# A change to a kernel

A Trainium2 kernel in raw Bass. Each change is traced through the code before it is run; then its result is given, and at the end why.

## The inputs

From the reference program:

~~~python
kernel_name = 'mk_seq_postln_d2_jaxref_r8_a5a202'
~~~

The reference program's inputs, by name, type and shape:

~~~text
L0_attn_x: float32 [1, 2048, 128]
L0_attn_wq: float32 [128, 128]
L0_attn_bq: float32 [128]
L0_attn_wk: float32 [128, 128]
L0_attn_bk: float32 [128]
L0_attn_wv: float32 [128, 128]
L0_attn_bv: float32 [128]
L0_attn_wo: float32 [128, 128]
L0_attn_bo: float32 [128]
L0_ffn_ln_gamma: float32 [128]
L0_ffn_ln_beta: float32 [128]
L0_ffn_router_w: float32 [8, 128]
L0_ffn_gate_up_w: float32 [8, 768, 128]
L0_ffn_down_w: float32 [8, 128, 384]
L0_ffn_shared_gate_up_w: float32 [256, 128]
L0_ffn_shared_down_w: float32 [128, 128]
L1_attn_gamma: float32 [128]
L1_attn_w_qkv: float32 [3072, 128]
L1_attn_w_out: float32 [128, 1024]
L1_ffn_ln1_w: float32 [128]
L1_ffn_ln1_b: float32 [128]
L1_ffn_ln2_w: float32 [128]
L1_ffn_ln2_b: float32 [128]
L1_ffn_conv_w: float32 [128, 1, 3]
L1_ffn_attn_w: float32 [128, 384]
L1_ffn_proj_w: float32 [128, 128]
L1_ffn_router_w: float32 [128, 4]
L1_ffn_expert_wv: float32 [4, 128, 1024]
L1_ffn_expert_proj: float32 [4, 512, 128]
~~~

## The kernel

This version passes the check below. Parts that the changes do not touch are left out, as marked.

~~~python
from contextlib import ExitStack
import concourse.bass as bass
from concourse import mybir
F32 = mybir.dt.float32
BF16 = mybir.dt.bfloat16
I32 = mybir.dt.int32
ALU = mybir.AluOpType
ACT = mybir.ActivationFunctionType
AX = mybir.AxisListType
P = 128
T = 2048
NT = T // P
BLK = 512
NB = T // BLK
TPB = BLK // P
PARTS = ((0, 8), (8, 16))
TABLE_TILES = max(hi - lo for lo, hi in PARTS)
HEADS, HD = 16, 8
NPACK = 4
HPP = HEADS // NPACK
# ... lines 21 to 29 left out
BIG_HEADS, BIG_HD = 8, 128
# ... lines 31 to 35 left out
class Core:
    def __init__(self, nc, stack):
        self.nc, self.used = nc, []
        self.psum = stack.enter_context(nc.psum_tensor("psum", [P, 8, BLK], F32))
    def sb(self, stack, name, shape, dt=F32):
        return stack.enter_context(self.nc.sbuf_tensor(name, shape, dt))
    def sem(self, stack, name):
        self.used.append(self.nc.alloc_semaphore(name))
        return self.used[-1]
# ... lines 45 to 51 left out
class Chain:
    def __init__(self, eng, sem):
        self.eng, self.sem, self.n = eng, sem, 0
    def link(self, ins):
        self.n += 1
        ins.then_inc(self.sem, 1)
    def settle(self):
        self.eng.wait_ge(self.sem, self.n)
S_BANK, S_SLOTS = 4, 3
SUM_BANK, OUT_BANK = 1, 2
AV_BANK = 7
P_SLOTS = 8
LEAD = 10.0
FINISH = 5
TURN_AFTER = 3
# ... lines 67 to 72 stand in the diff
        self.operands = [("k", 0), ("q", order[0])] + [("k", n) for n in range(1, NB)] + [("q", n) for n in order[1:]]
        self.packs = [(qb, p) for qb in order for p in range(NPACK)]
        self.steps = [(P_, kt) for P_, (qb, p) in enumerate(self.packs) for kt in range(self.key_tiles(qb))]
        self.first = {}
        for s, (pk, kt) in enumerate(self.steps):
            self.first.setdefault(pk, s)
        self.first[len(self.packs)] = len(self.steps)
        begin = [0.0]
# ... lines 81 to 83 left out
        for pk in range(len(self.packs)):
            mine = self.scores(pk)
# ... lines 86 to 102 left out
        self.lead = self.lay(ahead)
        self.halves = []
        for u in range(2 * len(self.steps)):
            row = self.items[self.sent(u - 1):self.sent(u)]
            self.halves.append([x for item in row for x in (item, behind.get(item)) if x and x != ("turn", 0)])
        self.last_max = max(u for u, row in enumerate(self.halves) if row)
        self.halves[self.last_max + TURN_AFTER].append(("turn", len(self.packs) - 1))
# ... lines 110 to 116 stand in the diff
        self.number = {}
        for n, item in enumerate(self.ring):
# ... lines 119 to 121 left out
        for item in self.ring:
# ... lines 123 to 129 left out
    def bank(self, entry):
        return S_BANK + self.place_of[entry] % S_SLOTS
    def lay(self, ahead):
        lead = [[] for _ in self.operands]
        left = list(ahead)
        for item in ahead:
# ... lines 136 to 144 stand in the diff
        return self.copies(self.operands.index(("k", c)), 2 * ((2 * self.packs[pk][1] + i) % 2))[0]
    def by_vector(self, s, v):
# ... lines 147 to 152 left out
    def chunks(self, qb):
        return qb + 1 if self.causal else NB
# ... lines 155 to 175 left out
    def first_col(self, s):
        pk, kt = self.steps[s]
        return P * max(0, kt - TPB * self.packs[pk][0]) if self.causal else 0
    def on_diagonal(self, s):
# ... lines 180 to 186 stand in the diff
    NS, NPK, NOP = len(plan.steps), len(plan.packs), len(plan.operands)
# ... lines 188 to 193 stand in the diff
    with ExitStack() as st:
        sem = lambda n: core.sem(st, f"{tag}_{n}")
# ... lines 196 to 198 left out
        OD = sb("OD", [P, NPACK, BLK])
# ... lines 200 to 205 left out
        sums, inverse = (nc.dram_tensor(f"{tag}_{n}", ((NB - 1) * HEADS, BLK), F32, kind="Internal").ap()
# ... lines 207 to 211 left out
        v_ready, v_done, consts_set = sem("v_ready"), sem("v_done"), sem("consts_set")
        bank_zeroed = sem("bank_zeroed")
        max_ready, max_done, mx_ready, row_first, row_ready = (
            sem(n) for n in ("max_ready", "max_done", "mx_ready", "row_first", "row_ready"))
# ... lines 216 to 223 left out
        def wait_slot(eng, n):
            item = plan.ring[n]
            if item[0] == "project":
# ... lines 227 to 232 stand in the diff
            if pk == 0:
                eng.wait_ge(row_first, 1)
            else:
                eng.wait_ge(row_ready, pk)
        def wait_bank(eng, entry):
# ... lines 238 to 245 left out
        def copy_of(s, v):
            which, n = plan.operands[s]
            u = SETS[v // 2][2 * (v % 2)]
            dst = (KS if which == "k" else QS)[:, u:u + 3:2, n * BLK:(n + 1) * BLK]
# ... lines 250 to 258 left out
        def gather_last(eng, p):
            for j in range(HPP):
                h, r = (HPP * p + j) * HD, 32 * j + HD
                eng.dma_start(num[h:h + HD, 1, :], OD[32 * j:32 * j + HD, p, :]).then_inc(gathered[p], 16)
                eng.dma_start(den[h:h + HD, :], OD[r:r + HD, p, :]).then_inc(gathered[p], 16)
        def last_gather(p):
            return 16 * 2 * HPP * (NB if p < NPACK - 1 else NB - 1)
        with nc.Block() as block:
            @block.sync
            def _(sp):
# ... lines 269 to 274 stand in the diff
                    wait_row(sp, pk)
# ... lines 276 to 314 left out
                for p in range(NPACK):
                    sp.wait_ge(shift_in[p], 16 * HPP * NB)
# ... lines 317 to 319 left out
            @block.gpsimd
# ... lines 321 to 326 stand in the diff
                    pool.tensor_copy(rows[:, i, :].rearrange("p (j d) -> p j d", j=HPP),
                                     heads[:, :, HD * i:HD * (i + 1)]).then_inc(consts_set, 1)
                def rotate(s):
                    u = s % 2
                    pool.wait_ge(turned, 2 * (s + 1))
                    pool.tensor_tensor(t1[:, u, :], t1[:, u, :], t2[:, u, :], ALU.add).then_inc(rot, 1)
# ... lines 333 to 336 left out
                def split_low(s):
                    u = s % 2
# ... lines 339 to 345 stand in the diff
                    split_rest(s)
# ... lines 347 to 349 left out
                pool.wait_ge(consts_set, 3)
# ... lines 351 to 380 left out
            def _(pe):
                def slot_of(item):
                    n = plan.number[item]
                    if n >= 2:
                        wait_slot(pe, n - 2)
                    return n % 2
                def project(s, j):
                    which, n = plan.operands[s]
                    if s < 2 and j == 0:
                        pe.wait_ge(*arrived[which])
                    if "x" in arrived and j == 0:
                        pe.wait_ge(*arrived["x"][n])
                    slot = slot_of(("project", s, j))
                    pe.matmul(ps[:, 2 * slot, :], w["w" + which + "r" * j][:, :], src_T[:, n * BLK:(n + 1) * BLK],
                              start=True, stop=True).then_inc(max_ready, 1)
                def values(g):
                    if g == 0:
# ... lines 398 to 408 stand in the diff
                        pe.wait_ge(low, s + 1)
                    if v:
                        wait_copies(pe, s, 2 * v - 1)
# ... lines 412 to 418 stand in the diff
                            mm = pe.matmul(ps[:, 4 + i, :], place[rows, which, t, u, :],
                                           terms[rows, s % 2, t, :], start=(t == 0), stop=(t == TERMS - 1))
                            if t == TERMS - 1 and i % 2:
                                mm.then_inc(place_ready, 1)
                def mask(banks, cols, neg, ready, each):
                    for m in range(2):
                        for half in range(2):
                            rows = slice(HALF * half, HALF * (half + 1))
                            mm = pe.matmul(ps[:, banks[half], cols], core.ident2[rows, m, :], neg[rows, m, :],
# ... lines 428 to 430 left out
                def turn(pk, bank):
# ... lines 432 to 434 left out
                    for qt in range(TPB):
                        mm = pe.matmul(ps[0:TR, bank, qt * P:(qt + 1) * P],
# ... lines 437 to 481 left out
                def product(s, half):
# ... lines 483 to 494 left out
                    for j in range(HPP):
                        e = HPP * s + j
                        mm = pe.matmul(ps[32 * j:32 * j + 2 * HD, AV_BANK, a:b], V[:, kt, HPP * p + j, :],
# ... lines 498 to 501 left out
                def early(k):
# ... lines 503 to 511 left out
                            front.logits(pe, n)
                    if k == front.WHEN["count"]:
# ... lines 514 to 524 stand in the diff
                    mine = plan.lead[s]
                    half = (len(mine) + 1) // 2
                    if s + 2 < NOP:
                        project(s + 2, 0)
                    for item in mine[:1]:
# ... lines 530 to 535 stand in the diff
                    place_set(s, 1)
                    for item in mine[max(1, half):]:
# ... lines 538 to 554 left out
                for i, bank in enumerate((OUT_BANK, SUM_BANK)):
                    mm = pe.matmul(ps[SELF:P, bank, :], rows[:, i, :], OD[:, NPACK - 1, :], start=True, stop=True)
                mm.then_inc(selected, 1)
            @block.scalar
            def _(act):
# ... lines 560 to 567 left out
                def evacuate(s, v):
                    which, dst, src = copy_of(s, v)
# ... lines 570 to 574 left out
                def od_copy(pk):
                    p, k = pk % NPACK, pk // NPACK
                    act.wait_ge(av_done, plan.first[pk + 1])
                    if k:
                        act.wait_ge(gathered[p], 16 * 2 * HPP * k)
                    act.activation(OD[:, p, :], ps[:, AV_BANK, :], ACT.Copy).then_inc(od_done, 1)
# ... lines 581 to 586 stand in the diff
                    if s + 1 < NOP:
                        split_high(s + 1)
                        split_middle(s + 1)
# ... lines 590 to 595 stand in the diff
                    if j == 0 and s >= 2:
                        act.wait_ge(av_done, s - 1)
                    act.activation(probs(HPP * s + j, c, BLK), ps[:, plan.bank(entry), c:BLK],
                                   ACT.Exp, scale=scale).then_inc(exp_done, 1)
# ... lines 600 to 620 left out
            def _(dve):
                def turn(s, j):
# ... lines 623 to 630 left out
                    src, by = ps[:, 2 * (k % 2), :], cs[:, j, n * BLK:(n + 1) * BLK]
# ... lines 632 to 634 left out
                    else:
                        dve.tensor_tensor(t[:, s % 2, :], src, by, ALU.mult).then_inc(turned, 1)
                def evacuate(s, v):
                    which, dst, src = copy_of(s, v)
                    dve.wait_ge(place_ready, NU * s + v + 1)
                    if which == "k":
                        dve.tensor_scalar(dst, src, kbias[:, 0:1], None, ALU.add).then_inc(placed_d, 1)
# ... lines 642 to 650 stand in the diff
                    else:
                        dve.tensor_copy(dst, src).then_inc(v_done, 1)
# ... lines 653 to 677 left out
                def finish_last():
# ... lines 679 to 681 left out
                    dve.wait_ge(finished, NB - 1)
# ... lines 683 to 685 left out
                    front.step(dve.reciprocal(rden[SELF:P, :], ps[SELF:P, SUM_BANK, :]))
                    dve.tensor_tensor(OT[SELF:P, cols], ps[SELF:P, OUT_BANK, :], rden[SELF:P, :], ALU.mult).then_inc(finished, 1)
# ... lines 688 to 698 stand in the diff
                    if s + 2 < NOP:
                        turn(s + 2, 0)
                    for item in mine[:1]:
                        max_item(item)
                    if s + 2 < NOP:
                        turn(s + 2, 1)
# ... lines 705 to 710 stand in the diff
                        max_item(item)
                wait_copies(dve, NOP - 1, NU - 1)
                dve.memset(ps[:, AV_BANK, :], 0.0).then_inc(bank_zeroed, 1)
                for s in range(NS):
                    for item in plan.halves[2 * s] + plan.halves[2 * s + 1]:
                        max_item(item)
# ... lines 717 to 722 stand in the diff
    E, tiles = rank.shape[2], rank.shape[1]
    e_in, e_out, done = act_pair
    m, r, v2, g1, g2 = (small[:, i, :] for i in range(5))
    def wide(v):
# ... lines 727 to 772 left out
    def __init__(self, core, st, tag, gate_up, down):
        self.src = (gate_up, down)
        self.sgu, self.sd = core.sb(st, f"{tag}_sgu", [P, 2 * P]), core.sb(st, f"{tag}_sd", [P, P])
        self.s_in = core.sem(st, f"{tag}_s_in")
    def load(self, sp):
        sp.dma_start(self.sgu[:, :], self.src[0]).then_inc(self.s_in, 16)
        sp.dma_start(self.sd[:, :], self.src[1]).then_inc(self.s_in, 16)
class Dispatch:
    def __init__(self, core, st, tag, E, K):
        self.E, self.K = E, K
        self.parts, at = {}, 0
        for name, n in (("ones", P), ("below", P), ("chain", TABLE_TILES * E), ("totals", E), ("earlier", E * E),
                        ("steps", TABLE_TILES), ("starts", TABLE_TILES * K + E - 1)):
            self.parts[name] = slice(at, at + n)
            at += n
        self.table = core.sb(st, f"{tag}_table", [P, at])
        self.table_in = core.sem(st, f"{tag}_table_in")
# ... lines 790 to 798 left out
    chain, totals = np.zeros((P, TABLE_TILES * E), f), np.zeros((P, E), f)
# ... lines 800 to 809 left out
        self.core, self.X, self.xnT, self.gamma = core, X, xnT, gamma
        sb = lambda n, s: core.sb(st, f"{tag}_{n}", s)
        self.norm = norm_tiles(sb)
        self.half = sb("half", [P, 2, TPB])
# ... lines 814 to 817 left out
        self.n_ready, self.turned, self.h_ready, self.kept = (
            core.sem(st, f"{tag}_{n}") for n in ("n_ready", "turned", "h_ready", "kept"))
    def begin(self, pool):
        pool.memset(self.half[:, 0, :], -0.5).then_inc(self.half_set, 1)
        pool.memset(self.half[:, 1, :], 0.5).then_inc(self.half_set, 1)
        pool.wait_ge(self.half_set, 2)
# ... lines 824 to 868 left out
        chain.link(dve.scalar_tensor_tensor(out=k, in0=root, scalar=float(P) ** 0.5, in1=scales[:, 0, cols],
                                            op0=ALU.mult, op1=ALU.mult))
# ... lines 871 to 875 left out
    def sync(self, sp):
        pass
class LastNorm:
    def __init__(self, core, st, tag, X, acc, out, order):
        self.core, self.X, self.acc, self.out, self.order = core, X, acc, out, order
        sb = lambda n, s: core.sb(st, f"{tag}_{n}", s)
        self.norm = norm_tiles(sb)
        self.half = sb("half", [P, TPB])
        self.half_set, self.var_ready, self.scale_ready, self.done, self.stored = (
            core.sem(st, f"{tag}_{n}") for n in ("half_set", "var_ready", "scale_ready", "done", "stored"))
    def begin(self, pool):
        pool.memset(self.half[:, :], -0.5).then_inc(self.half_set, 1)
        pool.wait_ge(self.half_set, 1)
# ... lines 889 to 897 left out
    def variance(self, dve, chain, g):
        stats, mv, both, scales, shift = self.norm
        cols = slice(g * TPB, (g + 1) * TPB)
        chain.link(dve.tensor_tensor(self.acc[:, cols, :], self.acc[:, cols, :], self.X[:, cols, :], ALU.add))
        chain.settle()
        tile_stats(dve, chain, self.acc, self.norm, range(g * TPB, (g + 1) * TPB))
        dve.tensor_scalar(both[:, 0, cols], mv[:, cols, 1], LN_EPS, None, ALU.add).then_inc(self.var_ready, 1)
    def length(self, dve, chain, g):
        pass
    def normalize(self, dve, chain, g):
        stats, mv, both, scales, shift = self.norm
        dve.wait_ge(self.scale_ready, self.order.index(g) + 1)
        for t in range(g * TPB, (g + 1) * TPB):
            ins = dve.tensor_scalar(self.acc[:, t, :], self.acc[:, t, :], mv[:, t, 0:1], scales[:, 0, t:t + 1],
                                    ALU.subtract, ALU.mult)
        ins.then_inc(self.done, 1)
    def sync(self, sp):
        rows = self.out.rearrange("(t p) c -> p t c", p=P)
        for n, g in enumerate(self.order):
            cols = slice(g * TPB, (g + 1) * TPB)
            sp.wait_ge(self.done, n + 1)
            sp.dma_start(rows[:, cols, :], self.acc[:, cols, :]).then_inc(self.stored, 16)
        sp.wait_ge(self.stored, 16 * NB)
TURN_BANK, NEXT_BANK = 6, 7
# ... lines 922 to 927 left out
        self.order = [g for mine in self.blocks for g in mine]
        self.slots = [K * len(t) + E - 1 for t in self.tiles]
        self.first = [sum(self.slots[:b]) for b in range(len(PARTS) + 1)]
        self.all = self.first[-1]
        self.collect, self.variance, self.length, self.normalize = {}, {}, {}, {}
# ... lines 933 to 942 left out
class Front:
    LOGITS = ((2, 0), (7, 0))
    COUNT = ((3, 0), (7, 0))
    PLACES = ((0, 0), (7, P))
    def __init__(self, core, st, tag, OT, X, acc, w, w_in, table, top2, xg, blank, order, early, weights, NF, room):
        self.core, self.OT, self.X, self.acc, self.w, self.w_in, self.table = core, OT, X, acc, w, w_in, table
        self.top2, self.xg, self.blank, self.order = top2, xg, blank, order
        E, K = self.E, self.K = table.E, table.K
        self.plan = PartPlan(E, K, order)
        self.weights, size = weights, 3 * NF * P
        self.ahead = [room[:, j * size:(j + 1) * size] for j in range(2 * BIG_HEADS * P // size)]
        self.early, self.late = range(early), range(early, NB)
# ... lines 955 to 968 left out
        sem = lambda n: core.sem(st, f"{tag}_{n}")
        sb = lambda n, s, dt=F32: core.sb(st, f"{tag}_{n}", s, dt)
        self.N, self.hT = sb("N", [P, NT, P]), sb("hT", [P, T])
        self.norm = norm_tiles(sb)
        self.half = sb("half", [P, 2, TPB])
# ... lines 974 to 979 left out
        self.pos, self.mine, self.posf = sb("pos", [P, MAXT * E]), sb("mine", [P, K, MAXT, E]), sb("posf", [P, K, MAXT])
        self.posi = sb("posi", [P, K, NT], I32)
        self.passed, self.ownf, self.own = sb("passed", [1, MAXJ, E]), sb("ownf", [1, MAXJ]), sb("own", [1, NP, MAXJ], I32)
        self.bias_added, self.p_ready, self.n_ready, self.n_turned, self.h_ready, self.lg_ready, self.shifted, self.kept = (
            sem(n) for n in ("bias_added", "p_ready", "n_ready", "n_turned", "h_ready", "lg_ready", "shifted", "kept"))
# ... lines 985 to 989 left out
        self.chain = Chain(None, sem("chain"))
# ... lines 991 to 1001 left out
    def begin(self, pool):
        pool.memset(self.half[:, :, :], -0.5).then_inc(self.half_set, 1)
        pool.wait_ge(self.half_set, 1)
# ... lines 1005 to 1010 left out
    def power(self, pool, n):
        stats, mv, both, scales, shift = self.norm
        k, cols = 2 if self.top2 else 1, self.block_cols(n)
        pool.wait_ge(self.var_ready, n + 1)
        pool.tensor_tensor(scales[:, 0:k, cols], both[:, 0:k, cols], self.half[:, 0:k, :], ALU.pow).then_inc(self.scale_ready, 1)
# ... lines 1016 to 1032 left out
    def load(self, sp, j, dst):
        b, i = self.plan.place(j)
        e = sp.value_load(self.own[0:1, b, i:i + 1], min_val=0, max_val=self.E - 1)
        return sp.dma_start(dst, self.weights[bass.ds(e, 1)].rearrange("o p n -> (o p) n"))
    def prefetch(self, sp):
        sp.wait_ge(self.own_ready, 1)
        for j, dst in enumerate(self.ahead):
            self.load(sp, j, dst).then_inc(self.ahead_in[j], 16)
    def project(self, pe, n):
        if n == 0:
            pe.wait_ge(*self.w_in)
        for i, t in enumerate(self.block_tiles(n)):
            mm = pe.matmul(self.core.psum[:, self.P_BANK[n], i * P:(i + 1) * P], self.OT[:, t * P:(t + 1) * P],
                           self.w["wo"][:, :], start=True, stop=True)
        mm.then_inc(self.p_ready, 1)
    def turn(self, pe, n):
        pe.wait_ge(self.n_ready, n + 1)
        if n and self.T_BANK[n] == self.T_BANK[n - 1]:
            pe.wait_ge(self.h_ready, n)
        for i, t in enumerate(self.block_tiles(n)):
            mm = pe.transpose(self.core.psum[:, self.T_BANK[n], i * P:(i + 1) * P], self.N[:, t, :], self.core.ident[:, :])
        mm.then_inc(self.n_turned, 1)
    def logits(self, pe, n):
        b = self.part_of(n)
        bank, at = self.LOGITS[b]
# ... lines 1058 to 1068 left out
        bank, at = self.COUNT[b]
# ... lines 1070 to 1076 left out
        bank, at = self.PLACES[b]
# ... lines 1078 to 1132 left out
        dve.tensor_scalar(self.hT[:, g * BLK:(g + 1) * BLK], self.core.psum[:, self.T_BANK[n], :], self.w["gamma"],
                          self.w["beta"], ALU.mult, ALU.add).then_inc(self.h_ready, 1)
    def routed(self, dve, b):
        E, K, step, plan, table = self.E, self.K, self.step, self.plan, self.table
        cols, n, psum = self.part_cols(b), len(plan.tiles[b]), self.core.psum
        bank, at = self.LOGITS[b]
# ... lines 1139 to 1149 left out
        bank, at = self.COUNT[b]
# ... lines 1151 to 1153 left out
        bank, at = self.PLACES[b]
        over, count, prior, base, until, pos = self.over, self.count_of, self.prior, self.base, self.until, self.pos
        mine, posf, passed, ownf = self.mine, self.posf, self.passed, self.ownf
# ... lines 1157 to 1185 left out
        self.chain.eng = dve
# ... lines 1187 to 1199 left out
        for _ in self.routed(dve, 0):
            pass
def expert_layer(core, tag, front, NF, xg, yg, shared, following, early, closing):
    nc, ps = core.nc, core.psum
    plan, w, acc, hT, X = front.plan, front.w, front.acc, front.hT, front.X
# ... lines 1205 to 1210 left out
        sem = lambda n: core.sem(st, f"{tag}_{n}")
# ... lines 1212 to 1218 left out
        chunks = [((0, 2), (2, (n + 5) // 3), ((n + 5) // 3, n)) for n in plan.slots]
# ... lines 1220 to 1243 left out
                def store(b, lo, hi):
                    sp.wait_ge(y_free, S + plan.first[b] + hi)
                    sp.dma_start(rows_of(yg[b], lo, hi), yout[:, plan.first[b] + lo:plan.first[b] + hi, :]).then_inc(stored[b], 16)
# ... lines 1247 to 1303 left out
                def turn(j):
                    b, i = plan.place(j)
                    for c, (lo, hi) in enumerate(chunks[b]):
                        if i == lo:
                            pe.wait_ge(x_in[b][c], 16)
                    if j >= 1:
                        pe.wait_ge(x_ready, j)
                    pe.transpose(ps[:, TURN_BANK, 0:P], xin[:, j, :], core.ident[:, :]).then_inc(turned, 1)
# ... lines 1312 to 1483 left out
EARLY_BLOCKS = (0, 1, 2)
NORM_ATOM = 27
class BlockNorm:
    def __init__(self, core, st, tag, X, hpad, rows, gamma, beta):
        sem = lambda n: core.sem(st, f"{tag}_{n}")
        sb = lambda n, s, dt=F32: core.sb(st, f"{tag}_{n}", s, dt)
        self.core, self.X, self.hpad, self.rows, self.gamma, self.beta = core, X, hpad, rows, gamma, beta
        self.N, self.norm = sb("N", [P, rows, TPB, P]), norm_tiles(sb)
        self.half = sb("half", [P, 2, TPB])
        self.half_set, self.var_ready, self.scale_ready, self.n_ready, self.turned = (
            sem(n) for n in ("half_set", "var_ready", "scale_ready", "n_ready", "turned"))
        self.h_ready, self.shifted, self.kept = sem("h_ready"), sem("shifted"), sem("kept")
    def cols(self, g):
        return slice(g * TPB, (g + 1) * TPB)
    def begin(self, pool):
        pool.memset(self.half[:, :, :], -0.5).then_inc(self.half_set, 1)
        pool.wait_ge(self.half_set, 1)
    def variance(self, dve, chain, g):
        stats, mv, both, scales, shift = self.norm
        tile_stats(dve, chain, self.X, self.norm, range(g * TPB, (g + 1) * TPB))
        var, one = mv[:, self.cols(g), 1], both[:, 0, self.cols(g)]
        chain.link(dve.tensor_scalar(one, var, LN_EPS, None, ALU.add))
        chain.settle()
        dve.scalar_tensor_tensor(out=both[:, 1, self.cols(g)], in0=one, scalar=LN_EPS, in1=var,
                                 op0=ALU.mult, op1=ALU.add).then_inc(self.var_ready, 1)
    def power(self, pool, n, g):
        stats, mv, both, scales, shift = self.norm
        pool.wait_ge(self.var_ready, n + 1)
        pool.tensor_tensor(scales[:, :, self.cols(g)], both[:, :, self.cols(g)], self.half[:, :, :],
                           ALU.pow).then_inc(self.scale_ready, 1)
# ... lines 1514 to 1526 left out
    def transpose(self, pe, n, bank):
        pe.wait_ge(self.n_ready, n + 1)
        for i in range(TPB):
            mm = pe.transpose(self.core.psum[:, bank, i * P:(i + 1) * P], self.N[:, n % self.rows, i, :], self.core.ident[:, :])
        mm.then_inc(self.turned, 1)
    def store(self, act, n, g, bank):
        act.wait_ge(self.turned, n + 1)
        act.activation(self.hpad[:, 2 + g * BLK:2 + (g + 1) * BLK], self.core.psum[:, bank, :], ACT.Identity,
                       bias=self.beta, scale=self.gamma).then_inc(self.h_ready, 1)
    def keep(self, act, n, g):
        stats, mv, both, scales, shift = self.norm
        act.wait_ge(self.shifted, n + 1)
        for t in range(g * TPB, (g + 1) * TPB):
            act.activation(self.X[:, t, :], self.X[:, t, :], ACT.Identity, bias=shift[:, t:t + 1],
                           scale=scales[:, 0, t:t + 1]).then_inc(self.kept, 1)
# ... lines 1542 to 1548 left out
        self.at, self.before, off, owner = [], [], 0, [None] * self.GROUPS
# ... lines 1550 to 1561 left out
        self.clock, self.turns, self.spreads, self.norms = 0.0, [], [], []
# ... lines 1563 to 1580 left out
        _, a = self.turns.pop(0)
# ... lines 1582 to 1590 left out
        _, a = self.spreads.pop(0)
# ... lines 1592 to 1600 left out
        values = [(t, c) for t in range(NT) for c in range(2)]
# ... lines 1602 to 1621 left out
    def __init__(self, core, st, tag, raw, w_in):
        sem = lambda n: core.sem(st, f"{tag}_{n}")
        self.core, self.raw, self.w_in = core, raw, w_in
        self.folded, self.kept_a, self.kept_d = sem("folded"), sem("kept_a"), sem("kept_d")
# ... lines 1626 to 1629 left out
        for n, (left, right) in enumerate((("wq", "wk"), ("wv", "wo"))):
# ... lines 1631 to 1645 left out
def big_head_attention(core, tag, xnT, X, raw, hpad, gamma, beta):
    nc, ps = core.nc, core.psum
    scale = float(BIG_HD) ** -0.5
    plan = KeyPlan()
    NA = len(plan.atoms)
    S_BANKS, G_BANK, O_BANK = 5, 5, 6
    W = P + 1
    with ExitStack() as st:
        sem = lambda n: core.sem(st, f"{tag}_{n}")
        sb = lambda n, s, dt=F32: core.sb(st, f"{tag}_{n}", s, dt)
        ST = sb("ST", [P, plan.GROUPS, TPB, BLK])
# ... lines 1657 to 1663 left out
        norm = BlockNorm(core, st, f"{tag}n", X, hpad, 1, gamma, beta)
        early = {g: n for n, g in enumerate(event[1] for event in plan.events if event[0] == "fold")}
        pad_set = sem("pad_set")
        ones_set, v_ready, v_a, v_d = sem("ones_set"), sem("v_ready"), sem("v_a"), sem("v_d")
# ... lines 1668 to 1676 left out
        with nc.Block() as block:
# ... lines 1678 to 1816 left out
            def _(dve):
                chain = Chain(dve, sem("chain"))
# ... lines 1819 to 1847 left out
                def accumulate(a, half):
# ... lines 1849 to 1856 left out
                    for i in range(2):
                        t = TPB * qb + 2 * half + i
                        ins = dve.scalar_tensor_tensor(out=X[:, t, :], in0=ps[:, O_BANK + half, i * W:i * W + P],
                                                       scalar=mine[:, i:i + 1], in1=X[:, t, :], op0=ALU.mult, op1=ALU.add)
                    ins.then_inc(added, 1)
                for event in plan.events:
# ... lines 1863 to 1871 left out
                    elif event[0] == "measure":
                        dve.wait_ge(added, 2 * (event[2] + 1))
                        norm.variance(dve, chain, event[1])
# ... lines 1875 to 1933 stand in the diff
        self.core, self.place, self.stage, self.columns, self.zeros = core, place, stage, columns, zeros
# ... lines 1935 to 1937 left out
        self.k_in, self.q_in, self.v_in, self.bias_in = (sem(n) for n in ("a0_k_in", "a0_q_in", "a0_v_in", "a0_bias_in"))
        self.x_in, self.cs_in = [sem(f"a0_x_in{n}") for n in range(NB)], [sem(f"a0_cs_in{n}") for n in range(NB)]
        self.a, self.kbias, self.xT, self.w, self.bias, self.cs = a, kbias, xT, w, bias, cs
        self.arrived = {"k": (self.k_in, 32), "q": (self.q_in, 32), "v": (self.v_in, 16), "bias": (self.bias_in, 7 * 16),
                        "x": [(s, 16) for s in self.x_in], "cs": [(s, 16) for s in self.cs_in]}
    def sync(self, sp):
        block = lambda n: slice(n * BLK, (n + 1) * BLK)
# ... lines 1945 to 1957 left out
        block = lambda n: slice(n * BLK, (n + 1) * BLK)
# ... lines 1959 to 1977 left out
        core = self.core
# ... lines 1979 to 1981 left out
        for i, dst in enumerate((core.ident2, core.neg2, core.neg2t)):
# ... lines 1983 to 1985 left out
def two_layers(nc, a, out):
    with ExitStack() as stack:
# ... lines 1988 to 1993 left out
        X = sb("X", [P, NT, P])
        AT = sb("AT", [P, T])
        place = sb("place", [P, 2, TERMS, PAIRS, P], BF16)
# ... lines 1997 to 2003 stand in the diff
        hpad = wide[:, 2 * BIG_HEADS * P:]
        xg, yg = ([nc.dram_tensor(f"{n}{b}", (((hi - lo) * 2 + 7) * P, P), F32, kind="Internal").ap()
                   for b, (lo, hi) in enumerate(PARTS)] for n in ("xg", "yg"))
        with ExitStack() as layer:
# ... lines 2008 to 2015 left out
            front0 = Front(core, fronts, "e0", AT, X, X, r0, (r0_in, 64), d0, True, xg, (blank, 16 * len(xg)), forward, 3,
                           a["l0_experts"], 3, wide)
            with ExitStack() as st:
# ... lines 2019 to 2021 left out
                KS = core.sb(st, "a0_KS", [P, PAIRS, T], BF16)
                QS = core.sb(st, "a0_QS", [P, PAIRS, T], BF16)
                V = core.sb(st, "a0_V", [P, NT, HEADS, 2 * HD])
                cs = core.sb(st, "a0_cs", [P, 2, T])
                stage = core.sb(st, "mask_stage", [P, 3, 2, P])
                opening = Opening(core, a, place, kbias, AT, w, bias, cs, stage, (columns, a["columns"]), zeros)
                def later(sp):
# ... lines 2029 to 2032 left out
                    sp.dma_start(d0.table[:, :], a["table8"]).then_inc(d0.table_in, 16)
                    sp.wait_ge(opening.zeroed, 1)
                    for x in xg:
# ... lines 2036 to 2042 stand in the diff
                following = LengthNorm(core, st, "n0", X, AT, col["l1_gamma"])
                expert_layer(core, "e0", front0, 3, xg, yg, e0, following, early,
# ... lines 2045 to 2048 left out
        with ExitStack() as layer:
# ... lines 2050 to 2052 left out
            d1 = Dispatch(core, layer, "d1", 4, 1)
            r1_in = core.sem(layer, "r1_in")
# ... lines 2055 to 2078 stand in the diff
                             [y[0:n * P, :] for y, n in zip(yg, slots)], None, following, [], None)
def constants():
# ... lines 2081 to 2149 left out
~~~

## The check

Each version is built for the chip and then run in the instruction-level simulator with its race detector on. The run must end, and the outputs must be finite and agree with the reference within bounds. A version can fail by a data race, a semaphore race, a deadlock, NaN or inf, wrong values, a read of memory that it has not written, or a refusal by the build. The simulator fills memory that was never written with NaN and refuses most reads of bytes that still belong to an earlier tile.

## Change 1, to the kernel above

~~~diff
--- before.py
+++ after.py
@@ -67,6 +67,8 @@
 SETS = ((0, 2, 4, 6), (1, 3, 5, 7))
 NU = 2 * len(SETS)
 EARLY = 2
+LATE_VALUES = 3
+CAUSAL_BEYOND = 21
 class Plan:
     def __init__(self, causal, order, beyond):
         self.causal, self.order = causal, order
@@ -110,7 +112,8 @@
         self.ring = [("project", s, j) for s in range(2) for j in range(2)]
         for s, mine in enumerate(self.lead):
             if s + 2 < len(self.operands):
-                self.ring += [("project", s + 2, 0)] + mine[:1] + [("project", s + 2, 1)] + mine[1:]
+                late = [("values", NB - 1)] if causal and s == LATE_VALUES else []
+                self.ring += [("project", s + 2, 0)] + mine[:1] + [("project", s + 2, 1)] + late + mine[1:]
             else:
                 self.ring += mine
         self.ring += [item for row in self.halves for item in row if item[0] == "scores"]
@@ -136,9 +139,12 @@
             if item[0] == "scores" and item[1] == 0:
                 lead[2 + item[4]].append(item)
                 left.remove(item)
-        half = (len(left) + 1) // 2
-        lead[2 + NB] += left[:half]
-        lead[3 + NB] += left[half:]
+        open_ = range(2 + self.chunks(self.order[0]), len(lead))
+        each = -(-(len(left) - 1) // len(open_))
+        left.remove(("turn", 0))
+        for n, s in enumerate(open_):
+            lead[s] += left[n * each:(n + 1) * each]
+        lead[2 + NB].insert(TURN_AFTER, ("turn", 0))
         return lead
     def placed(self, item):
         _, pk, i, qt, c, width = item
@@ -180,7 +186,7 @@
         pk, kt = self.steps[s]
         return self.causal and kt >= TPB * self.packs[pk][0]
 def small_head_stage(core, tag, src_T, w, bias, cs, arrived, KS, QS, V, place, kbias, OT, causal, order, beyond,
-                     tokens, opening, later, front):
+                     tokens, opening, later, front, conv):
     nc, ps = core.nc, core.psum
     scale = float(HD) ** -0.5
     plan = Plan(causal, order, beyond)
@@ -188,6 +194,8 @@
     H2 = BLK // 2
     TR = HPP * TERMS
     MAXIMA = len(plan.items)
+    V_ORDER = list(conv.SEQUENCE if conv else range(NB))
+    V_FIRST = NB - 1 if conv else NB
     SELF = P - HPP * HD
     def q_cols(qb, a, n):
         return slice(qb * BLK + a, qb * BLK + a + n)
@@ -227,6 +235,8 @@
                 eng.wait_ge(turned, 2 * item[1] + item[2] + 1)
             elif item[0] == "turn":
                 wait_row(eng, item[1])
+            elif item[0] == "values":
+                eng.wait_ge(v_done, NB)
             else:
                 eng.wait_ge(max_done, plan.scores_before[n] + 1)
         def wait_row(eng, pk):
@@ -269,6 +279,8 @@
                 if tokens:
                     opening.sync(sp)
                     sp.dma_start(tokens[0][:, :, :], tokens[1]).then_inc(tokens_in, 16)
+                if conv:
+                    conv.sync(sp)
                 later(sp)
                 def shift(pk):
                     qb, p = plan.packs[pk]
@@ -321,6 +333,10 @@
             def _(pool):
                 if opening:
                     opening.gpsimd(pool)
+                if conv:
+                    conv.norm.begin(pool)
+                    pool.memset(V[:, :, :, HD:], 1.0).then_inc(consts_set, 1)
+                    conv.norm.power(pool, 0, conv.LATE)
                 front.begin(pool)
                 heads = core.ident[:, :].rearrange("p (j r) -> p j r", j=HPP)
                 for i in range(2):
@@ -339,7 +355,8 @@
                     pool.wait_ge(mid, s + 1)
                     pool.tensor_tensor(terms[:, u, 2, :], t2[:, u, :], terms[:, u, 1, :], ALU.subtract).then_inc(low, 1)
                 rotate(0)
-                pool.memset(V[:, :, :, HD:], 1.0).then_inc(consts_set, 1)
+                if not conv:
+                    pool.memset(V[:, :, :, HD:], 1.0).then_inc(consts_set, 1)
                 if opening:
                     pool.memset(opening.zeros[:, :], 0.0).then_inc(opening.zeroed, 1)
                 for s in range(NOP):
@@ -398,11 +415,13 @@
                         pe.wait_ge(*arrived["v"])
                     if "x" in arrived:
                         pe.wait_ge(*arrived["x"][g])
+                    first = V_ORDER.index(g) < V_FIRST
+                    bank = 4 + g if first else 2 * slot_of(("values", g))
                     for i in range(TPB):
                         t = g * TPB + i
-                        mm = pe.matmul(ps[:, 4 + g, i * P:(i + 1) * P], src_T[:, t * P:(t + 1) * P],
+                        mm = pe.matmul(ps[:, bank, i * P:(i + 1) * P], src_T[:, t * P:(t + 1) * P],
                                        w["wv"][:, :], start=True, stop=True)
-                    mm.then_inc(v_ready, 1)
+                    mm.then_inc(v_ready if first else max_ready, 1)
                 def place_set(s, v):
                     which = 0 if plan.operands[s][0] == "k" else 1
                     if v == 0:
@@ -412,7 +431,7 @@
                     elif s:
                         wait_copies(pe, s - 1, NU - 1)
                     else:
-                        pe.wait_ge(v_done, NB)
+                        pe.wait_ge(v_done, V_FIRST)
                     for t in range(TERMS):
                         for i, u in enumerate(SETS[v]):
                             rows = slice(32 * i, 32 * (i + 1))
@@ -514,11 +533,21 @@
                         front.count(pe, 0)
                     if k == front.WHEN["chain"]:
                         front.chained(pe, 0)
-                for s in range(2):
-                    for j in range(2):
-                        project(s, j)
-                    for g in range(2):
-                        values(2 * s + g)
+                if conv:
+                    project(0, 0)
+                    project(0, 1)
+                    values(V_ORDER[0])
+                    project(1, 0)
+                    project(1, 1)
+                    conv.norm.transpose(pe, 0, conv.BANK)
+                    for g in V_ORDER[1:V_FIRST]:
+                        values(g)
+                else:
+                    for s in range(2):
+                        for j in range(2):
+                            project(s, j)
+                        for g in range(2):
+                            values(2 * s + g)
                 if opening:
                     opening.placed(pe)
                 for s in range(NOP):
@@ -530,6 +559,8 @@
                         max_item(item)
                     if s + 2 < NOP:
                         project(s + 2, 1)
+                    if conv and s == LATE_VALUES:
+                        values(V_ORDER[-1])
                     place_set(s, 0)
                     for item in mine[1:half]:
                         max_item(item)
@@ -581,6 +612,9 @@
                 if opening:
                     opening.scalar(act)
                     act.wait_ge(*arrived["bias"])
+                if conv:
+                    for g in conv.SEQUENCE[:-1]:
+                        conv.tap(act, g)
                 split_high(0)
                 split_middle(0)
                 for s in range(NOP):
@@ -590,6 +624,10 @@
                     for v in range(NU):
                         if not plan.by_vector(s, v):
                             evacuate(s, v)
+                    if conv and s == 0:
+                        conv.late_rows(act)
+                    if conv and s == 2:
+                        conv.norm.keep(act, 0, conv.LATE)
                 def exponential(s, j):
                     c, entry = plan.first_col(s), ("exp", HPP * s + j)
                     act.wait_ge(s_ready, plan.place_of[entry] + 1)
@@ -642,9 +680,16 @@
                     else:
                         dve.tensor_copy(dst, src).then_inc(placed_d, 1)
                 def values(g):
-                    dve.wait_ge(v_ready, g + 1)
+                    n = V_ORDER.index(g)
+                    if n < V_FIRST:
+                        bank = 4 + g
+                        dve.wait_ge(v_ready, n + 1)
+                    else:
+                        number = plan.number[("values", g)]
+                        bank = 2 * (number % 2)
+                        dve.wait_ge(max_ready, number + 1)
                     dst = V[:, g * TPB:(g + 1) * TPB, :, 0:HD]
-                    src = ps[:, 4 + g, :].rearrange("p (t h d) -> p t h d", h=HEADS, d=HD)
+                    src = ps[:, bank, :].rearrange("p (t h d) -> p t h d", h=HEADS, d=HD)
                     if bias:
                         add = bias["bv"][:, :].rearrange("p (h d) -> p h d", d=HD).unsqueeze(1).broadcast_to([P, TPB, HEADS, HD])
                         dve.tensor_tensor(dst, src, add, ALU.add).then_inc(v_done, 1)
@@ -688,11 +733,20 @@
                 if opening:
                     opening.vector(dve)
                     dve.wait_ge(*arrived["bias"])
-                for s in range(2):
-                    for j in range(2):
-                        turn(s, j)
+                if conv:
+                    conv.begin(dve)
+                    conv.norm.variance(dve, conv.chain, conv.LATE)
+                    conv.taps(dve, conv.SEQUENCE[0])
+                    conv.taps(dve, conv.SEQUENCE[1])
+                    conv.norm.normalize(dve, 0, conv.LATE)
+                for j in range(2):
+                    turn(0, j)
+                if conv:
+                    conv.taps(dve, conv.SEQUENCE[2])
+                for j in range(2):
+                    turn(1, j)
                 dve.wait_ge(consts_set, 3)
-                for g in range(NB):
+                for g in V_ORDER[:V_FIRST]:
                     values(g)
                 for s in range(NOP):
                     mine = plan.lead[s]
@@ -705,6 +759,10 @@
                     for v in range(NU):
                         if plan.by_vector(s, v):
                             evacuate(s, v)
+                    if conv and s == 0:
+                        conv.taps(dve, conv.LATE)
+                    if conv and s == LATE_VALUES:
+                        values(V_ORDER[-1])
                     if opening and s == 1:
                         opening.cast_masks(dve)
                     for item in mine[1:]:
@@ -717,6 +775,8 @@
                     for k in range(NB - 1):
                         if s == plan.first[NPACK * (k + 1)] + FINISH:
                             invert(k)
+                if conv:
+                    dve.wait_ge(conv.norm.kept, TPB)
                 front.vector_early(dve)
                 finish_last()
 def routing(dve, act_pair, chain, lg, prob, cand, pick, rank, small, top2):
@@ -1875,59 +1935,39 @@
                     elif event[0] == "normalize":
                         norm.normalize(dve, early[event[1]], event[1])
                 dve.wait_ge(added, 2 * NA)
-def norm_conv(core, tag, X, cT, hpad, gamma, beta, cw, early):
-    nc, ps = core.nc, core.psum
-    with ExitStack() as st:
+class Convolution:
+    SEQUENCE = (0, 2, 1, 3)
+    LATE = 3
+    BANK = 1
+    def __init__(self, core, st, tag, X, cT, hpad, gamma, beta, cw, early):
         sem = lambda n: core.sem(st, f"{tag}_{n}")
-        late = [g for g in range(NB) if g not in EARLY_BLOCKS]
-        norm = BlockNorm(core, st, tag, X, hpad, len(late), gamma, beta)
-        tap_ready = sem("tap_ready")
-        ordered = list(EARLY_BLOCKS) + late
-        with nc.Block() as block:
-            @block.sync
-            def _(sp):
-                for dst, src, arrived in early:
-                    sp.dma_start(dst, src).then_inc(arrived, 16)
-            @block.gpsimd
-            def _(pool):
-                norm.begin(pool)
-                for n, g in enumerate(late):
-                    norm.power(pool, n, g)
-            @block.tensor
-            def _(pe):
-                for n, g in enumerate(late):
-                    norm.transpose(pe, n, g)
-            @block.scalar
-            def _(act):
-                def tap(g):
-                    act.activation(cT[:, g * BLK:(g + 1) * BLK], hpad[:, g * BLK:(g + 1) * BLK], ACT.Copy,
-                                   scale=cw[:, 0:1]).then_inc(tap_ready, 1)
-                for g in EARLY_BLOCKS:
-                    tap(g)
-                for n, g in enumerate(late):
-                    norm.store(act, n, g, g)
-                    act.wait_ge(norm.h_ready, n + 1)
-                    tap(g)
-                    norm.keep(act, n, g)
-            @block.vector
-            def _(dve):
-                chain = Chain(dve, sem("chain"))
-                def taps(g):
-                    dve.wait_ge(tap_ready, ordered.index(g) + 1)
-                    mine = cT[:, g * BLK:(g + 1) * BLK]
-                    for k in (1, 2):
-                        chain.link(dve.scalar_tensor_tensor(out=mine, in0=hpad[:, g * BLK + k:(g + 1) * BLK + k],
-                                                            scalar=cw[:, k:k + 1], in1=mine, op0=ALU.mult, op1=ALU.add))
-                        chain.settle()
-                for g in late:
-                    norm.variance(dve, chain, g)
-                taps(EARLY_BLOCKS[0])
-                for n, g in enumerate(late):
-                    norm.normalize(dve, n, g)
-                for g in EARLY_BLOCKS[1:]:
-                    taps(g)
-                for g in late:
-                    taps(g)
+        self.cT, self.hpad, self.cw, self.early = cT, hpad, cw, early
+        self.norm = BlockNorm(core, st, tag, X, hpad, 1, gamma, beta)
+        self.tap_ready, self.ready = sem("tap_ready"), sem("ready")
+        self.chain = Chain(None, sem("chain"))
+        self.arrived = [(self.ready, self.SEQUENCE.index(g) + 1) for g in range(NB)]
+    def sync(self, sp):
+        for dst, src, arrived in self.early:
+            sp.dma_start(dst, src).then_inc(arrived, 16)
+    def begin(self, dve):
+        self.chain.eng = dve
+    def tap(self, act, g):
+        act.activation(self.cT[:, g * BLK:(g + 1) * BLK], self.hpad[:, g * BLK:(g + 1) * BLK], ACT.Copy,
+                       scale=self.cw[:, 0:1]).then_inc(self.tap_ready, 1)
+    def late_rows(self, act):
+        self.norm.store(act, 0, self.LATE, self.BANK)
+        act.wait_ge(self.norm.h_ready, 1)
+        self.tap(act, self.LATE)
+    def taps(self, dve, g):
+        dve.wait_ge(self.tap_ready, self.SEQUENCE.index(g) + 1)
+        mine = self.cT[:, g * BLK:(g + 1) * BLK]
+        for k in (1, 2):
+            ins = dve.scalar_tensor_tensor(out=mine, in0=self.hpad[:, g * BLK + k:(g + 1) * BLK + k],
+                                           scalar=self.cw[:, k:k + 1], in1=mine, op0=ALU.mult, op1=ALU.add)
+            if k == 1:
+                self.chain.link(ins)
+                self.chain.settle()
+        ins.then_inc(self.ready, 1)
 class Opening:
     def __init__(self, core, a, place, kbias, xT, w, bias, cs, stage, columns, zeros):
         sem = lambda n: core.sem(core.stack, n)
@@ -1997,7 +2037,7 @@
         kbias = sb("kbias", [P, 1])
         columns = sb("columns", [P, len(COLUMNS)])
         col = {n: columns[:, i:i + 1] for i, n in enumerate(COLUMNS)}
-        forward = list(range(NB))
+        forward, causal_order = list(range(NB)), [2, 3, 1, 0]
         wide = sb("big_raw", [P, 4 * BIG_HEADS * P + 2])
         raw = {n: wide[:, i * BIG_HEADS * P:(i + 1) * BIG_HEADS * P].rearrange("p (h n) -> p h n", n=P)
                for i, n in enumerate(("wq", "wv", "wk", "wo"))}
@@ -2036,7 +2076,7 @@
                         rows = x.rearrange("(t p) c -> p t c", p=P)
                         sp.dma_start(rows, zeros[:, :].unsqueeze(1).broadcast_to([P, x.shape[0] // P, P])).then_inc(blank, 16)
                 small_head_stage(core, "a0", AT, w, bias, cs, opening.arrived, KS, QS, V, place, kbias, AT, False,
-                                 forward, 13, (X, a["x"].rearrange("(t p) c -> p t c", p=P)), opening, later, front0)
+                                 forward, 13, (X, a["x"].rearrange("(t p) c -> p t c", p=P)), opening, later, front0, None)
             with ExitStack() as st:
                 big_in = {n: core.sem(layer, f"big_{n}_in") for n in ("qk", "vo")}
                 early = [(raw[n], a["l1_big_" + n], big_in["qk" if n[1] in "qk" else "vo"]) for n in ("wq", "wk", "wv", "wo")]
@@ -2055,24 +2095,28 @@
             XA = lsb("XA", [P, NT, P])
             slots = [hi - lo + 3 for lo, hi in PARTS]
             front1 = Front(core, layer, "e1", AT, X, XA, r1, (r1_in, 48), d1, False,
-                           [x[0:n * P, :] for x, n in zip(xg, slots)], (d1.table_in, 16), forward[::-1], 2, a["l1_experts"], 4, wide)
+                           [x[0:n * P, :] for x, n in zip(xg, slots)], (d1.table_in, 16), causal_order, 2, a["l1_experts"], 4, wide)
             with ExitStack() as st:
                 w = {n: core.sb(st, "a1_" + n, [P, P]) for n in ("wk", "wkr", "wq", "wqr", "wv")}
                 KS = core.sb(st, "a1_KS", [P, PAIRS, T], BF16)
                 QS = core.sb(st, "a1_QS", [P, PAIRS, T], BF16)
                 V = core.sb(st, "a1_V", [P, NT, HEADS, 2 * HD])
-                k_in, q_in, v_in, cs_in = (core.sem(st, n) for n in ("a1_k_in", "a1_q_in", "a1_v_in", "a1_cs_in"))
-                arrived = {"k": (k_in, 32), "q": (q_in, 32), "v": (v_in, 16), "cs": [(cs_in, 16)] * NB}
+                k_in, q_in, v_in = (core.sem(st, n) for n in ("a1_k_in", "a1_q_in", "a1_v_in"))
+                cs_in = [core.sem(st, f"a1_cs_in{n}") for n in range(NB)]
                 cs = core.sb(st, "a1_cs", [P, 2, T])
-                early = [(w[n][:, :], a["l1_" + n], {"k": k_in, "q": q_in, "v": v_in}[n[1]]) for n in w]
-                early.append((cs[:, :, :], a["rope1"], cs_in))
+                load = lambda n: (w[n][:, :], a["l1_" + n], {"k": k_in, "q": q_in, "v": v_in}[n[1]])
+                turns = lambda n: (cs[:, :, n * BLK:(n + 1) * BLK], a["rope1"][:, :, n * BLK:(n + 1) * BLK], cs_in[n])
+                early = [load("wk"), load("wkr"), turns(0), load("wv"), load("wq"), load("wqr"), turns(2), turns(1), turns(3)]
                 early += [(r1["wo"][:, :], a["l1_proj"], r1_in), (r1["rw"][:, :], a["l1_rw"], r1_in),
                           (r1["rank"][:, :, :], a["rank4"], r1_in)]
                 first = COLUMNS.index("cw0")
-                norm_conv(core, "o1", X, AT, hpad, col["l1_ln1_w"], col["l1_ln1_b"], columns[:, first:first + 3], early)
+                conv = Convolution(core, st, "o1", X, AT, hpad, col["l1_ln1_w"], col["l1_ln1_b"],
+                                   columns[:, first:first + 3], early)
+                arrived = {"k": (k_in, 32), "q": (q_in, 32), "v": (v_in, 16), "cs": [(s, 16) for s in cs_in],
+                           "x": conv.arrived}
                 small_head_stage(core, "a1", AT, w, None, cs, arrived, KS, QS, V, place, kbias, AT, True,
-                                 forward[::-1], 13, None, None,
-                                 lambda sp: sp.dma_start(d1.table[:, :], a["table4"]).then_inc(d1.table_in, 16), front1)
+                                 causal_order, CAUSAL_BEYOND, None, None,
+                                 lambda sp: sp.dma_start(d1.table[:, :], a["table4"]).then_inc(d1.table_in, 16), front1, conv)
             with ExitStack() as st:
                 following = LastNorm(core, st, "f1", X, XA, out, front1.plan.order)
                 expert_layer(core, "e1", front1, 4, [x[0:n * P, :] for x, n in zip(xg, slots)],
~~~

### Trace

1. The hunks in order:
   - Constants `LATE_VALUES = 3` and `CAUSAL_BEYOND = 21` are added.
   - `ring` gains `("values", 3)` at s=3, causal only.
   - `lay` spreads the leftover items over `open_` and re-inserts `("turn", 0)`.
   - `small_head_stage` takes `conv`, with `V_ORDER` and `V_FIRST`.
   - `wait_slot` gets a values case on `v_done`.
   - SP runs `conv.sync`. Pool runs `norm.begin`, an earlier V memset and `power`.
   - PE's `values` uses banks 4+g or a ring bank, and `place_set` waits for `V_FIRST`. PE gets a new opening order, a transpose into bank 1 and late values at s=3.
   - ACT gets taps, `late_rows` at s=0 and `keep` at s=2.
   - DVE gets variance, taps, normalize, late values and a `kept` wait.
   - `norm_conv` becomes `Convolution`, which drops a Block and adds semaphore `ready`.
   - Order becomes [2,3,1,0] and there are four `cs_in` semaphores.

2. Plan for a0 (not causal). `chunks(0)` = 4, so `open_` = range(6, 8), the old two slots. Taking 13 leftover items plus the turn, `each` = ceil(13/2) = 7, which gives 7 and 6, with the turn at index 3 of lead[6]. `late` is empty. Pack 0's scores all lie in lead[2..5], so the turn still follows them.

3. Plan for a1. Operands are k0, q2, k1, k2, k3, q3, q1, q0. `chunks(2)` = 3, so pack 0 fills lead[2..4] and `open_` = 5, 6, 7. Can an item in lead[5] need an operand not yet copied? A pack on q2 needs k0..k2 and q2, operand indices at most 3. If every chunk makes an item, pack 1 has 2·4·3 = 24 score items, and 21 extras stay inside it. The lines that fill `ahead` are left out; on that reading nothing needs q3 in lead[5]. The turn in lead[6] follows lead[4].

4. Ring slots around the late values. At s=3 PE issues `project(5, 0)`, `mine[:1]`, `project(5, 1)`, then `values(3)`, which matches the `ring` line with `late` after `("project", s + 2, 1)`. Let `project(5, 1)` have number n. `values(3)` has n+1 and waits for n-1, which is `mine[0]`, through `max_done`. It increments `max_ready` to n+2, and DVE waits for `number + 1` = n+2. The next score n+2 waits for `turned` of n, and n+3 waits for `v_done` 4. DVE gives three early increments and one late one, so 4 is reached exactly. DVE runs `values` before `mine[1:]`, hence before the items that need it. The `scores_before` counting lines are left out.

5. Early values banks. `V_ORDER` = [0, 2, 1, 3] and `V_FIRST` = 3, so banks 4, 6, 5. DVE waits for `v_ready` 1, 2, 3 in the same order. `place_set(0, 0)` writes 4..7 after `v_done` 3; bank 7 has no early user in this stage. Closed.

6. Opening on PE against DVE: is there a cycle?
   - ACT taps 0, 2, 1 have no wait. hpad was filled in the preceding Block.
   - DVE runs variance, then `taps(0)` (`ready` 1), `taps(2)` (2), and normalize, which needs Pool's `scale_ready` from `power`. Pool's power waits for `var_ready` 1, issued first.
   - PE: `project(0, ·)` needs `ready` 1, `values(0)` the same, and `project(1, 0)` needs `ready` 2 and `turned` 1 for slot 0.
   - DVE reaches `turn(0, ·)` after normalize, which needs nothing from PE, so `turned` reaches 2.
   - Transpose needs `n_ready` 1, already given. `values(1)` needs `ready` 3, from `taps(1)` after `turn(0, ·)`.
   - DVE then turns operand 1. There is no cycle.

7. Late block. On ACT at s=0, after its evacuations, `store` waits for `turned` of the norm (1, from the transpose), writes hpad, waits for `h_ready` 1 and taps block 3. DVE at s=0 then waits for `tap_ready` 4 and makes `ready` 4. PE meanwhile needs only `ready` 3 for `project(2, ·)` (k1) at s=0 and for `project(3, ·)` (k2) 2. `project(4, 0)` at s=2 is k3 and waits for 4, by then supplied. DVE's `turn(2, ·)` at s=0 comes before its wait. No deadlock.

8. Bank 1 question. The transpose writes bank 1 and ACT reads it in `store`; scores use a pair of banks per slot, which may include bank 1. Are they ordered? lead[0] and lead[1] are empty; the first scores are in lead[2]. Before them at s=2 PE runs `project(4, 0)`, which waits for `ready` 4, behind DVE's taps, behind `tap_ready` 4, behind ACT's `h_ready` wait, set by the very store that read bank 1. Projects write only banks 0 and 2. The PSUM page of the Trainium skill makes any two-engine same-bank overlap an error; this chain excludes it.

9. Taps on DVE. The k=1 instruction links and settles, then k=2 reads the same AT block, so the same-engine hazard is covered. The k=2 write increments `ready`, and PE reads only after it. Without a settle after k=2, the next DVE instruction touches other bytes: other blocks, `t1`/`t2`, or N. `self.chain.eng` is set by `conv.begin` before variance. hpad reads for block 3 reach block 2's tail, filled earlier.

10. X and keep. ACT waits for `shifted` 1, then four activations raise `kept` to 4, and DVE waits for TPB = 4 before `front.vector_early`. Normalize's reads precede `shifted` in the left-out body, which this diff does not edit. Closed at the printed wait.

11. AT is src_T, cT and OT. OT writes come after the step loop has started, while PE's last reads (`project(7, ·)` at s=5 and `values(3)`) are seen by DVE through `max_ready`.

12. Pool and consts. The two `rows` copies and one V memset give `consts_set` 3, one engine, waited only as 3. The ones in V[..., HD:] are disjoint from the values in 0:HD. The `half` memset is waited before pow.

13. Loads. wk and wkr give `k_in` 32, wq and wqr give `q_in` 32, `v_in` is 16, r1 has three loads for 48, each `cs_in` is 16. Operand 1 needs rope block 2; the line waiting on `arrived["cs"]` in DVE's turn is left out, but a list per block is the form that a0 already uses.

14. Space and semaphores. N adds 4·128·4 = 2 KiB plus small norm tiles to a1's peak; `ready` and three more `cs_in` add four semaphores. Totals cannot be formed from the printed lines.

15. Query order [2,3,1,0]. Front1 receives the same list; if its parts are consecutive pairs they are {2,3} and {1,0}, the old sets. The last block is still 0, with 16 steps, beyond FINISH = 5.

16. Forecast. No printed line yields a failure. The riskiest new access is the transpose through bank 1, closed by `pe.wait_ge(*arrived["x"][n])` at `project(4, 0)`. The residual risk is in hidden plan, cs-wait and capacity lines. The version is expected to pass.

Verdict before the run: it passes the check (chance of passing: 77 in 100).

### Result

The version passed the check. It also gave the right result on a Trainium2 chip.

## Why change 1 passed

A near version deadlocked:

~~~text
DeadlockException: Deadlock detected!
simulate(): machine quiescent with 8 timeline(s) still parked — deadlock:
  Core 0: DVE is stuck at I-27629 (TensorReduce, kernel.py:705): a1_max_ready (Sem158) is 337 and must be >= 338. Everything found on this core that adds to it has run; PE I-24901 (Matmult, kernel.py:445) is the last in program order.
  Core 0: PE is stuck at I-24921 (EventSemaphore, just before kernel.py:1099): a1_max_done (Sem159) is 319 and must be >= 320. DVE I-27629 (TensorReduce, kernel.py:705) would add 1, but DVE is stuck at it.
[cut]
~~~

From that version to this one:

~~~diff
--- before.py
+++ after.py
@@ -416,10 +416,11 @@
                     if "x" in arrived:
                         pe.wait_ge(*arrived["x"][g])
-                    bank = 4 + g if V_ORDER.index(g) < V_FIRST else 2 * slot_of(("values", g))
+                    first = V_ORDER.index(g) < V_FIRST
+                    bank = 4 + g if first else 2 * slot_of(("values", g))
                     for i in range(TPB):
                         t = g * TPB + i
                         mm = pe.matmul(ps[:, bank, i * P:(i + 1) * P], src_T[:, t * P:(t + 1) * P],
                                        w["wv"][:, :], start=True, stop=True)
-                    mm.then_inc(v_ready, 1)
+                    mm.then_inc(v_ready if first else max_ready, 1)
                 def place_set(s, v):
                     which = 0 if plan.operands[s][0] == "k" else 1
@@ -681,7 +682,12 @@
                 def values(g):
                     n = V_ORDER.index(g)
-                    dve.wait_ge(v_ready, n + 1)
+                    if n < V_FIRST:
+                        bank = 4 + g
+                        dve.wait_ge(v_ready, n + 1)
+                    else:
+                        number = plan.number[("values", g)]
+                        bank = 2 * (number % 2)
+                        dve.wait_ge(max_ready, number + 1)
                     dst = V[:, g * TPB:(g + 1) * TPB, :, 0:HD]
-                    bank = 4 + g if n < V_FIRST else 2 * (plan.number[("values", g)] % 2)
                     src = ps[:, bank, :].rearrange("p (t h d) -> p t h d", h=HEADS, d=HD)
                     if bias:
~~~

The change makes block 3's values a member of the ring in the causal stage: `late = [("values", NB - 1)] if causal and s == LATE_VALUES else []`. Ring members are counted on `max_ready`: DVE's late `values` takes its number from `plan.number` and waits for `number + 1`. The count holds only if each numbered item raises `max_ready` once. `mm.then_inc(v_ready if first else max_ready, 1)` does that for the late block, and DVE waits on the same semaphore in its `else` branch.

The near version took a ring slot through `slot_of(("values", g))` but still ran `mm.then_inc(v_ready, 1)`. From that item on, `a1_max_ready` runs one short of the numbers. The message fits: `a1_max_ready` stands at 337, DVE's TensorReduce I-27629 needs 338, and everything found that adds to the semaphore has run. PE is stuck needing `a1_max_done` 320 at 319, an increment that I-27629 itself would give. So PE waits for DVE, and DVE for an increment that no instruction in the program is left to give. In the near version every later DVE wait was met one ring item late, by the item after its own, so the wait for the last ring item could never be met. That the missing unit is the values item is read from the differing lines; the message does not name it.

The trace in hindsight. The forecast was right. Step 4 decided it: it counted `max_ready` through `values(3)` to n+2 and matched DVE's `number + 1`, the very place where the near version broke.

Step 7's numbers stand on recount: k1 is block 1, third in `SEQUENCE`, so `project(2, ·)` waits for `ready` 3, and k2 is block 2, second in it, so `project(3, ·)` waits for `ready` 2. Step 8 words the PSUM page too broadly: two engines collide in the same bank and 32-partition quadrant, not in different quadrants of one bank. Here both accesses cover all partitions, so its conclusion stands.

Steps 3, 4, 10, 13, 14 and 15 leaned on left-out lines: the filling of `ahead`, `scores_before`, normalize's body, the cs wait, totals and the parts. The pass settles them for the simulator, and one right chip run agrees.

To carry over. When an item joins a numbered ring that producers and consumers count on one semaphore, check that its producer raises that semaphore once and its consumer waits on the same number, and that both issue it where the ring list places it.
